# Two attention layers over 32 head pairs with a gated output

A Trainium2 kernel in raw Bass, and a series of changes to it. Each change is traced through the code, then its result is given.

Two batches and two layers form four segments of eight head pairs, so the tensor, vector, scalar and sync engines walk 32 pairs of eight key tiles, partly in Fori loops and partly unrolled. For each pair the tensor engine computes the products for score maxima one or two pairs ahead, beside the pair's scores and value products. The vector engine reduces the maxima and splits them into bfloat16 parts, and the scalar engine takes exponentials and copies the sums out of PSUM. The sync engine moves operand rows through DRAM scratch into two-slot buffers, gpsimd does parts of the normalisation, bias and division, and EXTRA places projections and transposes for other segments at fixed steps. The ordering between engines, and much of the ordering within one, comes from counted semaphores.

## The inputs

The reference program's inputs, by name, type and shape:

~~~text
L0_attn_x: float32 [2, 1024, 128]
L0_attn_Wq: float32 [128, 128]
L0_attn_bq: float32 [128]
L0_attn_Wk: float32 [128, 128]
L0_attn_bk: float32 [128]
L0_attn_Wv: float32 [128, 128]
L0_attn_bv: float32 [128]
L0_attn_Wo: float32 [128, 128]
L0_attn_bo: float32 [128]
L0_ffn_Wq: float32 [128, 128]
L0_ffn_bq: float32 [128]
L0_ffn_Wk: float32 [128, 128]
L0_ffn_bk: float32 [128]
L0_ffn_Wv: float32 [128, 128]
L0_ffn_bv: float32 [128]
L0_ffn_Wp: float32 [128, 128]
L0_ffn_bp: float32 [128]
L0_ffn_Wr: float32 [15, 128]
L0_ffn_br: float32 [15]
L0_ffn_Ws: float32 [2, 128]
L0_ffn_bs: float32 [2]
L0_ffn_temperature: float32 [16, 1, 1]
L0_ffn_query_embedding: float32 [16, 1, 8]
~~~

## The kernel

This version passes the check below. Parts that the changes do not touch are left out, as marked.

~~~python
import concourse.bass as bass
from concourse import mybir
from contextlib import ExitStack
F32 = mybir.dt.float32
BF16 = mybir.dt.bfloat16
ALU = mybir.AluOpType
ACT = mybir.ActivationFunctionType
AX = mybir.AxisListType
B, S, D, H = 2, 1024, 128, 16
DH = D // H
TILES = S // 128
HALF = 512
PAIRS = H // 2
SEGMENTS = 2 * B
ALL_PAIRS = SEGMENTS * PAIRS
NG = H - 1
TOP = 3
EPS = 1e-5
COMBOS = 6
CROWS = COMBOS * DH
MROWS = 3 * DH
MAIN_PARTS = {"q": (0, 0, 1), "k": (1, 0, 0)}
VROW = DH + 1
VPAIR = 2 * TILES * VROW
AHEAD = 4
FIRST_STEPS = (2, 1, 2, 1, 2, 1, 2, 1)
W_COLS = {}
# ... lines 28 to 32 left out
W_WIDTH = _at
COLS = ["bq1", "bk1", "bq2", "bk2", "qe", "temp"]
R_COLS = {}
# ... lines 36 to 39 left out
R_WIDTH = _at
OUTW = D + NG + 2
EXTRA = {}
def _plan():
    def put(at, kind, g, n):
        EXTRA[at] = (kind, g, n)
    for at, kind, n in (((1, 0), "t", 0), ((1, 1), "t", 1), ((1, 2), "q", 0), ((1, 3), "q", 1),
                        ((1, 6), "k", 0), ((1, 7), "k", 1), ((2, 0), "v", 0), ((2, 1), "v", 1)):
        put(at, kind, 1, n)
    for b in range(B):
        p = PAIRS * (b + 1) + 1
        for s, kind, n in ((1, "y", 0), (2, "y", 1), (8, "t", 0), (9, "t", 1), (10, "q", 0), (11, "q", 1),
                           (14, "n", 0), (15, "n", 1), (16, "k", 0), (17, "k", 1), (18, "v", 0), (19, "v", 1)):
            put((p + s // TILES, s % TILES), kind, b if kind == "y" else B + b, n)
    for n in range(3):
        put((ALL_PAIRS - 1, n + 1), "z", 0, n)
_plan()
SUMS_STEP, SUMS_AT = 6, [PAIRS, 2 * PAIRS, ALL_PAIRS - 2]
TURN_STEP = 5
def later(p, s, steps):
    return (p + (s + steps) // TILES, (s + steps) % TILES)
def extra_at(p, s):
    return [EXTRA[p, s]] if isinstance(p, int) and (p, s) in EXTRA else []
def extras_before(p, s=0):
    return sum(at < (p, s) for at in EXTRA)
def due(s, first=False):
    tiles = [s + AHEAD] if not first else range(sum(FIRST_STEPS[:s]), sum(FIRST_STEPS[:s + 1]))
    return [(1 + i // TILES, i % TILES) for i in tiles]
def moe_attention_program(nc, x, wmat, wcol, wrow, out, qc, kc, os_, rs_):
    ctx = ExitStack()
    with ctx:
        def sb(name, shape, dt=F32):
            return ctx.enter_context(nc.sbuf_tensor(name, shape, dt))
        def sem(name):
            return ctx.enter_context(nc.semaphore(name))
        X = sb("X", [128, B, TILES, D])
        W = sb("W", [128, W_WIDTH])
        C = sb("C", [128, len(COLS)])
        R = sb("R", [128, R_WIDTH])
        col = {n: C[:, i:i + 1] for i, n in enumerate(COLS)}
        w = {n: W[:, a:b] for n, (a, b) in W_COLS.items()}
        row = {n: R[:, a:b] for n, (a, b) in R_COLS.items()}
        qbias = sb("qbias", [128, 1])
        head_scale = sb("head_scale", [128, 1])
        soft = sb("soft", [128, 3])
        stats = sb("stats", [128, TILES, 6])
        mv = sb("mv", [128, TILES, 2])
        var = sb("var", [128, TILES])
# ... lines 88 to 91 left out
        XN = sb("XN", [128, TILES, D])
        XNT = sb("XNT", [128, S])
        QT = sb("QT", [128, S])
        QR = sb("QR", [128, S])
        KR = sb("KR", [128, S])
        QB = sb("QB", [128, 3, S], BF16)
        KB = sb("KB", [128, 3, S], BF16)
        SQ = sb("SQ", [128, S])
        N2 = sb("N2", [128, S])
        LN2 = sb("LN2", [128, S])
        Y = sb("Y", [128, S])
        VA = sb("VA", [128, ALL_PAIRS, VPAIR])
        STQ = sb("STQ", [128, 2, 2, S], BF16)
        STK = sb("STK", [128, 2, S], BF16)
        MXQ = sb("MXQ", [128, 2, 2, S], BF16)
        MXK = sb("MXK", [128, 2, S], BF16)
        VR = sb("VR", [128, 2, VPAIR])
        NM = sb("NM", [128, 2, 2 * TILES])
        NB = sb("NB", [2 * TILES, 2, 2, 128], BF16)
        PT = sb("PT", [128, 2, 4, HALF])
        E = sb("E", [128, 2, HALF])
        ON = sb("ON", [128, S])
        DEN = sb("DEN", [128, S])
        DC = sb("DC", [128, 128])
        RC = sb("RC", [128, 128])
        RDEN = sb("RDEN", [128, S])
        ONN = sb("ONN", [128, S])
        Z = sb("Z", [128, TILES, OUTW])
        GL = sb("GL", [128, TILES, NG + 2])
        GE = sb("GE", [128, TILES, NG + 2])
        GM = sb("GM", [128, 2, TILES])
        T8 = sb("T8", [128, TILES, 8])
        GS = sb("GS", [128, 2, TILES])
        GR = sb("GR", [128, 2, TILES])
        G3 = sb("G3", [128, 3, TILES])
        SW = sb("SW", [128, TILES, 2])
        gate = sb("gate", [128, TILES])
        ST = ctx.enter_context(nc.psum_tensor("ST", [128, 2, HALF], F32))
        MX = ctx.enter_context(nc.psum_tensor("MX", [128, 2, 2 * HALF], F32))
        PV = ctx.enter_context(nc.psum_tensor("PV", [128, HALF], F32))
        XB = ctx.enter_context(nc.psum_tensor("XB", [128, HALF], F32))
# ... lines 133 to 136 left out
        FIRST = [("t", 0), ("t", 1), ("q", 0), ("k", 0), ("q", 1), ("k", 1), ("v", 0), ("v", 1)]
        x_loaded = [sem(f"x_loaded{b}") for b in range(B)]
        w_loaded = sem("w_loaded")
        ones_ready = sem("ones_ready")
        fill_ready = sem("fill_ready")
        ld_first = sem("ld_first")
        scaled = sem("scaled")
# ... lines 144 to 155 left out
        xb_full = sem("xb_full")
        stats_dve, var_ready, ln_pool = sem("stats_dve"), sem("var_ready"), sem("ln_pool")
        xn_first, xn_ready = sem("xn_first"), sem("xn_ready")
        xnt_ready = sem("xnt_ready")
# ... lines 160 to 167 left out
        on_ready, last_dve = sem("on_ready"), sem("last_dve")
        biased, y_taken = sem("biased"), sem("y_taken")
        z_ready, z_taken = sem("z_ready"), sem("z_taken")
        g_dve, g_act, out_ready, out_stored = sem("g_dve"), sem("g_act"), sem("out_ready"), sem("out_stored")
        ITERATIONS = ALL_PAIRS // 2
        SPANS = [(0, 1), (1, 2), (2, 4), (4, 5), (5, 6), (6, 8), (8, 9), (9, 10), (10, 15), (15, 16)]
        def xb_use(p, s):
            return p + 1 + extras_before(p, s) + (s >= TURN_STEP)
        G_STEPS, G_BEFORE = 18, 5
        block = ctx.enter_context(nc.Block())
        def wait(eng, s, value):
            if not isinstance(value, int) or value > 0:
                eng.wait_ge(s, value)
        def store_main(eng, g, q=True):
            for c, part in enumerate(MAIN_PARTS["q" if q else "k"]):
                eng.dma_start((qc if q else kc)[c, D * g:D * (g + 1), :], QB[:, part, :] if q else KB[:, 2 - part, :])\
                   .then_inc(main_stored if g else first_main, 16)
        def store_rest(eng, g, q=True):
            scratch, B3 = (qc, QB) if q else (kc, KB)
            eng.dma_start(scratch[3:6, D * g:D * (g + 1), :].rearrange("c p t -> p c t"), B3[:, :, :])\
               .then_inc(rest_stored if g else first_rest, 16)
        MAIN, REST = 6 * 16, 2 * 16
        @block.sync
        def _(sp):
# ... lines 192 to 198 left out
            def load_max(p, u):
                for hh in range(2):
                    rows = slice(64 * hh, 64 * hh + MROWS)
                    sp.dma_start(MXQ[rows, u, hh, :], qc[0:3, bass.ds(DH * (2 * p + hh), DH), :]).then_inc(ld_mx[u], 16)
                    sp.dma_start(MXK[rows, u, :], kc[0:3, bass.ds(DH * (2 * p + hh), DH), :]).then_inc(ld_mx[u], 16)
            def load_scores(p, u):
                for hh in range(2):
                    sp.dma_start(STQ[64 * hh:64 * hh + CROWS, u, hh, :], qc[:, bass.ds(DH * (2 * p + hh), DH), :])\
                      .then_inc(ld_st[u], 16)
                    sp.dma_start(STK[64 * hh:64 * hh + CROWS, u, :], kc[:, bass.ds(DH * (2 * p + hh), DH), :])\
                      .then_inc(ld_st[u], 16)
                sp.dma_start(VR[:, u, :], VA[:, bass.ds(p, 1), :]).then_inc(ld_st[u], 16)
            def load_shift(u):
                for hh in range(2):
                    for part in range(2):
                        r = 64 * hh + CROWS + part
                        sp.dma_start(STQ[r:r + 1, u, hh, :], NB[TILES * hh:TILES * (hh + 1), u, part, :])\
                          .then_inc(ld_m[u], 16)
            def store_result(p, u):
                for hh in range(2):
                    for qh in range(2):
                        g = 2 * hh + qh
                        sp.dma_start(os_[bass.ds(2 * p + hh, 1), qh], E[32 * g:32 * g + VROW, u, :])\
                          .then_inc(e_store[u], 16)
            def pair(p, u, first=False, left=3):
# ... lines 224 to 233 left out
                if left >= 1:
                    sp.wait_ge(nm_ready, p + 2)
                    load_shift(1 - u)
            sp.wait_ge(fill_ready, 2)
            for part, q_there, k_there in ((0, q_first, k_first), (1, q_second, k_second)):
                for kind, there in (("q", q_there), ("k", k_there)):
# ... lines 240 to 253 left out
            load_max(1, 1)
            sp.wait_ge(fill_ready, 4)
            sp.wait_ge(q_third, 1)
            store_rest(sp, 0)
# ... lines 258 to 277 left out
            for left in (2, 1, 0):
                p = ALL_PAIRS - 1 - left
                pair(p, p % 2, left=left)
            sp.wait_ge(evac, ALL_PAIRS)
            store_result(ALL_PAIRS - 1, 1)
            for b in range(B):
# ... lines 284 to 288 left out
            for u in range(2):
                sp.wait_ge(e_store[u], ALL_PAIRS // 2 * 64)
        @block.tensor
        def _(pe):
            def maxima(pm, u, qt, it):
                if qt == 0 and isinstance(pm, int) and pm == 0:
                    pe.wait_ge(ld_first, 12 * 16)
                elif qt == 0:
                    pe.wait_ge(ld_mx[u], 64 * (it + u))
                for hh in range(2):
                    wait(pe, mx_taken, 2 * TILES * pm + 2 * qt + hh - 1)
                    for kh in range(2):
                        here = slice(kh * HALF, (kh + 1) * HALF)
                        last = nc.tensor.matmul(MX[:, hh, here], MXQ[:, u, hh, qt * 128:(qt + 1) * 128],
                                                MXK[:, u, here], start=True, stop=True)
                    last.then_inc(mx_ready, 1)
            bank_use = [None]
            def wait_bank(turned):
                if bank_use[0] is None:
                    wait(pe, nm_ready, turned)
                    return
                kind, g, n = bank_use[0]
# ... lines 311 to 314 left out
                else:
                    reader = {"t": xnt_ready, "q": q_rest, "k": k_rest, "v": v_ready, "y": y_taken, "z": z_taken}
                    pe.wait_ge(reader[kind], 2 * g + n + 1)
                bank_use[0] = None
            def turn_maxima(pm, u):
                pe.wait_ge(mx_taken, 2 * TILES * pm + 2 * TILES)
                wait_bank(pm)
                nc.tensor.transpose(XB[0:2 * TILES, 0:128], NM[:, u, :], w["ident"]).then_inc(xb_full, 1)
            def scores(p, u, s, half):
                for hh in range(2):
                    j = 2 * half + hh
                    n = 4 * TILES * p + 4 * s + j
                    wait(pe, exp_done, n - 1)
                    nc.tensor.matmul(ST[:, j % 2, :], STK[:, u, s * 128:(s + 1) * 128],
                                     STQ[:, u, hh, half * HALF:(half + 1) * HALF],
                                     start=True, stop=True).then_inc(st_ready, 1)
            def values(p, u, s):
                pe.wait_ge(exp_done, 4 * TILES * p + 4 * s + 4)
                if s == 0:
                    wait(pe, evac, p)
                for j in range(4):
                    half, hh = j // 2, j % 2
                    g = 2 * hh + half
                    v = (hh * TILES + s) * VROW
                    last = nc.tensor.matmul(PV[32 * g:32 * g + VROW, :], VR[:, u, v:v + VROW],
                                            PT[:, s % 2, j, :], start=(s == 0), stop=(s == TILES - 1))
                last.then_inc(pv_done, 1)
            def pair(p, u, it, first=False, left=2):
                pe.wait_ge(ld_st[u], 80 * it + 80)
                pe.wait_ge(ld_m[u], 64 * it + 64)
                for s in range(TILES):
                    if s == TURN_STEP and left >= 1:
                        turn_maxima(p + 1, 1 - u)
                    scores(p, u, s, 0)
                    for i, (ahead, qt) in enumerate(due(s, first)):
                        if i == 1:
                            scores(p, u, s, 1)
                        if ahead <= left:
                            maxima(p + ahead, (u + ahead) % 2, qt, it + (u + ahead) // 2)
                    if len(due(s, first)) == 1:
                        scores(p, u, s, 1)
# ... lines 356 to 359 left out
                    for kind, g, n in extra_at(p, s):
                        wait_bank(min(p + 1 + (s >= TURN_STEP), ALL_PAIRS))
                        tile(kind, g, n, XB[:, :]).then_inc(xb_full, 1)
                        bank_use[0] = (kind, g, n)
            def body(it, first=False, last=False):
                pair(2 * it, 0, it, first, left=1 if last else 2)
                pair(2 * it + 1, 1, it, left=0 if last else 2)
            def tile(kind, g, n, to):
# ... lines 368 to 394 left out
                else:
                    pe.wait_ge(on_ready, B + g + 1)
                    for t in range(3 * n, min(3 * n + 3, TILES)):
                        last = nc.tensor.matmul(to[:, t % 3 * OUTW:(t % 3 + 1) * OUTW],
                                                ONN[:, t * 128:(t + 1) * 128], w["p2"], start=True, stop=True)
                return last
            pe.wait_ge(w_loaded, 48)
            pe.wait_ge(scaled, 2)
            for kind, n in FIRST:
                tile(kind, 0, n, first_bank[kind, n]).then_inc(first_full, 1)
            for qt in range(TILES):
                maxima(0, 0, qt, 0)
            turn_maxima(0, 0)
            pe.wait_ge(pv_zero, 1)
            for lo, hi in SPANS:
                if hi - lo == 1:
                    body(lo, first=lo == 0, last=hi == ITERATIONS)
                else:
                    wait_bank(2 * lo + 1)
                    with pe.Fori(lo, hi) as it:
                        body(it)
            values(ALL_PAIRS - 1, 1, TILES - 1)
            pe.wait_ge(exp_done, 4 * TILES * ALL_PAIRS)
            for n in range(3):
                tile("z", 1, n, last_bank[n]).then_inc(z_ready, 1)
        @block.scalar
        def _(act):
            def pair(p, u, it, first=False):
                for s in range(TILES):
                    step = TILES * p + s
                    for j in range(4):
                        n = 4 * step + j
                        act.wait_ge(st_ready, n + 1)
                        if j == 0:
                            wait(act, pv_done, step - 1)
                        nc.scalar.activation(PT[:, s % 2, j, :], ST[:, j % 2, :], ACT.Exp).then_inc(exp_done, 1)
                        if s == 1 and j == 1 and not first:
                            copy_out(p, 1 - u, 64 * (it - 1 + u))
                    for name, g, n in act_extras.pop((p, s), []) if isinstance(p, int) else []:
                        act_extra(name, g, n, p, s)
            def copy_out(pairs, u, stored):
                act.wait_ge(pv_done, TILES * pairs)
                wait(act, e_store[u], stored)
                nc.scalar.copy(E[:, u, :], PV[:, :]).then_inc(evac, 1)
            def body(it, first=False):
                pair(2 * it, 0, it, first)
                pair(2 * it + 1, 1, it)
            def act_extra(name, g, n, p, s, full=None):
# ... lines 443 to 453 left out
                elif name in ("q", "k"):
                    if n == 0 and g == 1:
                        act.wait_ge(first_main, MAIN)
                        act.wait_ge(first_rest, REST)
                    elif n == 0 and g > 1:
                        act.wait_ge(main_stored, MAIN * (g - 1))
                        act.wait_ge(rest_stored, REST * (g - 1))
# ... lines 461 to 485 left out
            def gates(b):
                act.wait_ge(g_dve, G_STEPS * b + G_BEFORE)
                nc.scalar.activation(GE[:, :, :], GL[:, :, :], ACT.Exp).then_inc(g_act, 1)
            act.wait_ge(x_loaded[0], 16)
            act.wait_ge(ln_pool, 2)
            for t in range(TILES):
                nc.scalar.activation(XN[:, t, :], X[:, 0, t, :], ACT.Identity, bias=shift[:, t:t + 1],
                                     scale=rstd[:, t:t + 1]).then_inc(xn_first, 1)
            for full, (kind, n) in enumerate(FIRST):
                if kind in ("t", "q", "k"):
                    act_extra(kind, 0, n, None, None, full)
                if (kind, n) == ("k", 0):
                    act_extra("q second", 0, 0, None, None, full)
                if (kind, n) == ("k", 1):
                    for name, m in (("k second", 0), ("q second", 1), ("k second", 1)):
                        act_extra(name, 0, m, None, None, full)
            act.wait_ge(small_ready, 2)
            nc.scalar.activation(soft[:, 1:2], soft[:, 0:1], ACT.Exp, scale=-1.0).then_inc(small_act, 1)
            act.wait_ge(small_act, 1)
            nc.scalar.activation(soft[:, 2:3], soft[:, 1:2], ACT.Ln, bias=1.0).then_inc(small_act, 1)
            act_extras = {}
            for (p, s), (kind, g, n) in sorted(EXTRA.items()):
                after = later(p, s, 1)
                if kind in ("t", "q", "k", "n"):
                    act_extras.setdefault((p, s), []).append((kind, g, n))
                if kind == "k" or (kind == "q" and g < B):
                    act_extras.setdefault(after, []).append((kind + " second", g, n))
                if kind == "n" and n == 1:
                    act_extras.setdefault(after, []).append(("rsqrt", g, n))
                if kind == "z" and n == 2:
                    act_extras.setdefault(after, []).append(("gates", g, n))
            for lo, hi in SPANS:
                if hi - lo == 1:
                    body(lo, first=lo == 0)
                else:
                    with act.Fori(lo, hi) as it:
                        body(it)
            assert not act_extras
            copy_out(ALL_PAIRS, 1, 64 * (ALL_PAIRS // 2 - 1))
            gates(1)
        @block.vector
        def _(dve):
            def maximum(pm, u, qt):
                for hh in range(2):
                    dve.wait_ge(mx_ready, 2 * TILES * pm + 2 * qt + hh + 1)
                    c = hh * TILES + qt
                    nc.vector.tensor_reduce(NM[:, u, c:c + 1], MX[:, hh, :], AX.X, ALU.max, negate=True)\
                      .then_inc(mx_taken, 1)
            def split_maxima(pm, u, stored, use):
                dve.wait_ge(xb_full, use + 1)
                wait(dve, ld_m[u], stored)
                nc.vector.tensor_copy(NB[:, u, 0, :], XB[0:2 * TILES, 0:128]).then_inc(nm_first, 1)
                dve.wait_ge(nm_first, pm + 1)
                nc.vector.tensor_tensor(NB[:, u, 1, :], XB[0:2 * TILES, 0:128], NB[:, u, 0, :], ALU.subtract)\
                  .then_inc(nm_ready, 1)
            def pair(p, u, it, extras, left=2, first=False):
                for s in range(TILES):
                    if s == TURN_STEP and left >= 1:
                        split_maxima(p + 1, 1 - u, 64 * (it + u), p + 1 + extras)
                    for ahead, qt in due(s, first):
                        if ahead <= left:
                            maximum(p + ahead, (u + ahead) % 2, qt)
                    for kind, g, n in norm_steps.get((p, s), []) if isinstance(p, int) else []:
                        if kind == "stats":
                            token_stats(g, g - B, n)
                        else:
                            norm(g)
                    if s == SUMS_STEP and isinstance(p, int) and p in SUMS_AT:
                        reciprocals(SUMS_AT.index(p))
                    for kind, g, n in extra_at(p, s):
                        use = xb_use(p, s)
                        extras += 1
                        if kind in ("q", "k", "v", "y", "z"):
                            dve_extra(kind, g, n, XB[:, :], use)
                        if kind == "z" and n == 2:
                            gates(0)
            def body(it, extras, first=False, last=False):
                pair(2 * it, 0, it, extras, left=1 if last else 2, first=first)
                if isinstance(it, int):
                    extras = extras_before(2 * it + 1)
                pair(2 * it + 1, 1, it, extras, left=0 if last else 2)
            def dve_extra(kind, g, n, src, use=None, full=None):
                layer = 1 if g < B else 2
                here = slice(n * HALF, (n + 1) * HALF)
                if kind in ("q", "k"):
                    if kind == "q" and layer == 2:
                        return
                    dve.wait_ge(q_first if kind == "q" else k_first, 2 * g + n + 1)
                    rest, part = (QR, QB[:, 0, here]) if kind == "q" else (KR, KB[:, 2, here])
                    bias = qbias[:, :] if kind == "q" else col[f"bk{layer}"]
                    nc.vector.scalar_tensor_tensor(rest[:, here], src, bias, part, ALU.add, ALU.subtract)\
                      .then_inc(q_rest if kind == "q" else k_rest, 1)
                    return
                if full is None:
                    dve.wait_ge(xb_full, use + 1)
                else:
                    dve.wait_ge(first_full, full + 1)
                if kind == "v":
                    for t in range(4):
                        where = VA[:, PAIRS * g:PAIRS * (g + 1), :]\
                            .rearrange("p j (e k d) -> p j e k d", e=2, k=TILES)[:, :, :, 4 * n + t, 0:DH]\
                            .rearrange("p j e d -> p (j e) d")
                        last = nc.vector.tensor_tensor(
                            where, src[:, t * 128:(t + 1) * 128].rearrange("p (h d) -> p h d", d=DH),
                            row[f"bv{layer}"].rearrange("p (h d) -> p h d", d=DH), ALU.add)
                    last.then_inc(v_ready, 1)
                elif kind == "y":
                    dve.wait_ge(biased, g + 1)
                    Xh = X[:, g, 4 * n:4 * n + 4, :].rearrange("p t c -> p (t c)")
                    nc.vector.tensor_tensor(Xh, src, Xh, ALU.add).then_inc(y_taken, 1)
                elif kind == "z":
                    take_z(n, src)
            def take_z(n, src):
                m = min(3, TILES - 3 * n)
                return nc.vector.tensor_copy(Z[:, 3 * n:3 * n + m, :],
                                             src[:, 0:m * OUTW].rearrange("p (t c) -> p t c", t=m))\
                         .then_inc(z_taken, 1)
            def token_stats(g, b, n):
                if g >= B:
                    dve.wait_ge(y_taken, 2 * b + n + 1)
                for t in range(4 * n, 4 * n + 4):
                    last = nc.vector.bn_stats(stats[:, t, :], X[:, b, t, :])
                last.then_inc(stats_dve, 1)
            def norm(g):
                wait(dve, ln_pool, 2 * g)
                dve.wait_ge(stats_dve, 3 * g + 2)
                for t in range(TILES):
                    last = nc.vector.bn_aggr(mv[:, t, :], stats[:, t, :])
                last.then_inc(stats_dve, 1)
                dve.wait_ge(stats_dve, 3 * g + 3)
                nc.vector.tensor_scalar(var[:, :], mv[:, :, 1], EPS, None, ALU.add).then_inc(var_ready, 1)
                nc.vector.tensor_scalar(neg_mean[:, :], mv[:, :, 0], -1.0, None, ALU.mult).then_inc(var_ready, 1)
            def reciprocals(e):
                dve.wait_ge(dc_loaded, 16 * e + 16)
                nc.vector.reciprocal(RC[:, :], DC[:, :]).then_inc(dc_ready, 1)
            def gates(b):
                steps = [0]
                def then(ins):
                    steps[0] += 1
                    ins.then_inc(g_dve, 1)
                    dve.wait_ge(g_dve, G_STEPS * b + steps[0])
                if b == 1:
                    for n in range(3):
                        dve.wait_ge(z_ready, n + 1)
                        take_z(n, last_bank[n])
                dve.wait_ge(z_taken, 3 * b + 3)
                then(nc.vector.tensor_tensor(GL[:, :, :], Z[:, :, D:OUTW],
                                             row["brs"].unsqueeze(1).to_broadcast([128, TILES, NG + 2]), ALU.add))
                part = [slice(0, NG), slice(NG, NG + 2)]
                for i in range(2):
                    then(nc.vector.tensor_reduce(GM[:, i, :], GL[:, :, part[i]], AX.X, ALU.max))
                for i in range(2):
                    n = part[i].stop - part[i].start
                    then(nc.vector.tensor_tensor(GL[:, :, part[i]], GL[:, :, part[i]],
                                                 GM[:, i, :].unsqueeze(2).to_broadcast([128, TILES, n]),
                                                 ALU.subtract))
                assert steps[0] == G_BEFORE
                dve.wait_ge(g_act, b + 1)
                for t in range(TILES):
                    last = nc.vector.max(T8[:, t, :], GE[:, t, 0:NG])
                then(last)
                for i in range(2):
                    then(nc.vector.tensor_reduce(GS[:, i, :], GE[:, :, part[i]], AX.X, ALU.add))
                then(nc.vector.reciprocal(GR[:, :, :], GS[:, :, :]))
                then(nc.vector.tensor_reduce(G3[:, 0, :], T8[:, :, 0:TOP], AX.X, ALU.add))
                then(nc.vector.tensor_tensor(G3[:, 0, :], G3[:, 0, :], GR[:, 0, :], ALU.mult))
                then(nc.vector.tensor_tensor(SW[:, :, :], GE[:, :, part[1]],
                                             GR[:, 1, :].unsqueeze(2).to_broadcast([128, TILES, 2]), ALU.mult))
                then(nc.vector.tensor_tensor(G3[:, 1, :], SW[:, :, 0], SW[:, :, 1], ALU.add))
                then(nc.vector.tensor_tensor(G3[:, 1, :], G3[:, 1, :], SW[:, :, 0], ALU.mult))
                then(nc.vector.tensor_tensor(G3[:, 2, :], G3[:, 0, :], SW[:, :, 1], ALU.mult))
                then(nc.vector.tensor_scalar(G3[:, 1, :], G3[:, 1, :], 2.0, None, ALU.mult))
                then(nc.vector.tensor_scalar(G3[:, 2, :], G3[:, 2, :], 2.0 * TOP, None, ALU.mult))
                then(nc.vector.tensor_tensor(gate[:, :], G3[:, 1, :], G3[:, 2, :], ALU.add))
                dve.wait_ge(biased, B + b + 1)
                for t in range(TILES):
                    last = nc.vector.scalar_tensor_tensor(X[:, b, t, :], Z[:, t, 0:D], gate[:, t:t + 1],
                                                          X[:, b, t, :], ALU.mult, ALU.add)
                last.then_inc(out_ready, 1)
                assert steps[0] == G_STEPS, steps[0]
            for tile in (MXQ, MXK):
                nc.vector.memset(tile[:].bitcast(F32), 0.0).then_inc(fill_ready, 1)
            nc.vector.memset(half_neg[:, :], -0.5).then_inc(small_ready, 1)
            dve.wait_ge(x_loaded[0], 16)
            for n in range(2):
                token_stats(0, 0, n)
            norm(0)
            nc.vector.memset(STK[:, :, :], 1.0).then_inc(fill_ready, 1)
            dve.wait_ge(w_loaded, 48)
            nc.vector.tensor_scalar(w["q1"], w["q1"], DH ** -0.5, None, ALU.mult).then_inc(scaled, 1)
            nc.vector.tensor_scalar(qbias[:, :], col["bq1"], DH ** -0.5, None, ALU.mult).then_inc(scaled, 1)
            dve.wait_ge(scaled, 2)
            nc.vector.scalar_tensor_tensor(soft[:, 0:1], col["temp"], -1.0, col["temp"], ALU.mult, ALU.max)\
              .then_inc(small_ready, 1)
            for full, (kind, n) in enumerate(FIRST):
                if kind in ("q", "k"):
                    dve_extra(kind, 0, n, first_bank[kind, n], full=full)
            dve.wait_ge(ones_ready, 1)
            for full, (kind, n) in enumerate(FIRST):
                if kind == "v":
                    dve_extra(kind, 0, n, first_bank[kind, n], full=full)
            nc.vector.memset(STQ[:].bitcast(F32), 0.0).then_inc(fill_ready, 1)
            for qt in range(TILES):
                maximum(0, 0, qt)
            split_maxima(0, 0, 0, 0)
            nc.vector.memset(PV[:, :], 0.0).then_inc(pv_zero, 1)
            dve.wait_ge(small_act, 2)
            nc.vector.scalar_tensor_tensor(head_scale[:, :], col["temp"], 0.0, soft[:, 2:3], ALU.max, ALU.add)\
              .then_inc(small_ready, 1)
            dve.wait_ge(small_ready, 3)
            nc.vector.tensor_scalar(head_scale[:, :], head_scale[:, :], DH ** -0.5, None, ALU.mult)\
              .then_inc(small_ready, 1)
            dve.wait_ge(x_loaded[1], 16)
            for n in range(2):
                token_stats(1, 1, n)
            norm(1)
            norm_steps = {}
            for (p, s), (kind, g, n) in EXTRA.items():
                if kind == "y":
                    norm_steps.setdefault(later(p, s, 1), []).append(("stats", g + B, n))
                if kind == "y" and n == 1:
                    norm_steps.setdefault(later(p, s, 2), []).append(("norm", g + B, n))
            for lo, hi in SPANS:
                extras = extras_before(2 * lo)
                if hi - lo == 1:
                    body(lo, extras, first=lo == 0, last=hi == ITERATIONS)
                else:
                    with dve.Fori(lo, hi) as it:
                        body(it, extras)
            dve.wait_ge(on_loaded, 3 * 32 + 64)
            nc.vector.reciprocal(RDEN[:, :], DEN[:, :]).then_inc(last_dve, 1)
            dve.wait_ge(last_dve, 1)
            nc.vector.tensor_tensor(ONN[:, :], ON[:, :], RDEN[:, :], ALU.mult).then_inc(on_ready, 1)
            gates(1)
        @block.gpsimd
        def _(pool):
            nc.gpsimd.memset(VA[:, :, :], 1.0).then_inc(ones_ready, 1)
            def norm(g, b):
                pool.wait_ge(var_ready, 2 * g + 1)
                if g == 1:
                    pool.wait_ge(xn_first, TILES)
                elif g > 1:
                    pool.wait_ge(xn_ready, g - 1)
                nc.gpsimd.tensor_tensor(rstd[:, :], var[:, :], half_neg[:, :], ALU.pow).then_inc(ln_pool, 1)
                pool.wait_ge(ln_pool, 2 * g + 1)
                pool.wait_ge(var_ready, 2 * g + 2)
                nc.gpsimd.tensor_tensor(shift[:, :], neg_mean[:, :], rstd[:, :], ALU.mult).then_inc(ln_pool, 1)
                if g == 0:
                    return
                pool.wait_ge(ln_pool, 2 * g + 2)
                wait(pool, xnt_ready, 2 * g)
                for t in range(TILES):
                    last = nc.gpsimd.tensor_scalar(XN[:, t, :], X[:, b, t, :], rstd[:, t:t + 1],
                                                   shift[:, t:t + 1], ALU.mult, ALU.add)
                last.then_inc(xn_ready, 1)
            def third(g, layer):
                if layer == 1:
                    pool.wait_ge(q_second, 2 * g + 2)
                    nc.gpsimd.tensor_tensor(QB[:, 2, :], QR[:, :], QB[:, 1, :], ALU.subtract).then_inc(q_third, 1)
                pool.wait_ge(k_second, 2 * g + 2)
                nc.gpsimd.tensor_tensor(KB[:, 0, :], KR[:, :], KB[:, 1, :], ALU.subtract).then_inc(k_third, 1)
            def store(g, q):
                store_main(pool, g, q)
                store_rest(pool, g, q)
            def queries2(g):
                k = [9 * (g - B)]
                def then(ins):
                    k[0] += 1
                    ins.then_inc(q_pool, 1)
                    pool.wait_ge(q_pool, k[0])
# ... lines 756 to 767 left out
            def add_bias(b, layer):
                if layer == 1 and b == 0:
                    pool.wait_ge(xn_first, TILES)
                else:
                    pool.wait_ge(xn_ready, B * (layer - 1) + b)
                nc.gpsimd.tensor_tensor(X[:, b], X[:, b], row["bo1" if layer == 1 else "bp"].unsqueeze(1)
                                        .to_broadcast([128, TILES, D]), ALU.add).then_inc(biased, 1)
            def reload(e):
                for u in range(2):
                    pool.wait_ge(e_store[u], 256 * e + 256)
                wait(pool, on_ready, e)
                for qh in range(2):
                    here = slice(qh * HALF, (qh + 1) * HALF)
                    src = os_[H * e:H * (e + 1), qh]
                    pool.dma_start(ON[:, here], src[:, 0:DH, :]).then_inc(on_loaded, 16)
                    if e == SEGMENTS - 1:
                        pool.dma_start(DEN[:, here], src[:, DH:VROW, :].to_broadcast([H, DH, HALF]))\
                            .then_inc(on_loaded, 16)
            def divide(e):
                heads = slice(H * e, H * (e + 1))
                pool.dma_start(DC[:, :], os_[heads, :, DH, :].rearrange("h a (k n) -> (h a) k n", n=128))\
                    .then_inc(dc_loaded, 16)
                pool.wait_ge(dc_ready, e + 1)
                pool.dma_start(rs_[heads].rearrange("h (k n) -> (h k) n", n=128), RC[:, :]).then_inc(rc_stored, 16)
                pool.wait_ge(rc_stored, 16 * e + 16)
                pool.dma_start(RDEN[:, :], rs_[heads].unsqueeze(1).to_broadcast([H, DH, S])).then_inc(r_loaded, 16)
                pool.wait_ge(r_loaded, 16 * e + 16)
                pool.wait_ge(on_loaded, 32 * e + 32)
                nc.gpsimd.tensor_tensor(ONN[:, :], ON[:, :], RDEN[:, :], ALU.mult).then_inc(on_ready, 1)
            norm(0, 0)
            pool.wait_ge(w_loaded, 48)
            third(0, 1)
            norm(1, 1)
            for b in range(B):
                add_bias(b, 1)
# ... lines 803 to 807 left out
            for b in range(B):
                reload(b)
                divide(b)
                norm(B + b, b)
                add_bias(b, 2)
                queries2(B + b)
# ... lines 814 to 820 left out
_INS = ["x", "wmat", "wcol", "wrow"]
def kernel(**inputs):
    import numpy as np
    import concourse.bacc as bacc
    from concourse.bass_utils import run_bass_kernel_spmd
    a = {n: np.asarray(v) for n, v in inputs.items()}
    L1 = {n: a["L0_attn_" + n] for n in ("x", "Wq", "bq", "Wk", "bk", "Wv", "bv", "Wo", "bo")}
    L2 = {n: a["L0_ffn_" + n] for n in ("Wq", "bq", "Wk", "bk", "Wv", "bv", "Wp", "bp", "Wr", "br", "Ws", "bs",
# ... lines 829 to 844 left out
    args = [nc.dram_tensor(n, arrays[n].shape, F32, kind="ExternalInput").ap() for n in _INS]
    args.append(nc.dram_tensor("out", (B * S, D), F32, kind="ExternalOutput").ap())
    args.append(nc.dram_tensor("q_parts", (COMBOS, SEGMENTS * D, S), BF16).ap())
    args.append(nc.dram_tensor("k_parts", (COMBOS, SEGMENTS * D, S), BF16).ap())
    args.append(nc.dram_tensor("head_sums", (SEGMENTS * H, 2, VROW, HALF), F32).ap())
    args.append(nc.dram_tensor("reciprocals", (SEGMENTS * H, S), F32).ap())
    moe_attention_program(nc, *args)
    r = run_bass_kernel_spmd(nc, [arrays], core_ids=[0])
    return np.asarray(r.results[0]["out"]).reshape(B, S, D)
~~~

## The check

Each version is built for the chip and then run in the instruction-level simulator with its race detector on. The run must end, and the outputs must be finite and agree with the reference within bounds. A version can fail by a data race (a PSUM bank conflict among them), a semaphore race, a deadlock, NaN or inf, wrong values, a read of memory that it has not written, or a refusal by the build. The simulator fills memory that was never written with NaN and refuses most reads of bytes that still belong to an earlier tile.

## Change 1, to the kernel above

~~~diff
--- before.py
+++ after.py
@@ -545,11 +545,6 @@
                     for ahead, qt in due(s, first):
                         if ahead <= left:
                             maximum(p + ahead, (u + ahead) % 2, qt)
-                    for kind, g, n in norm_steps.get((p, s), []) if isinstance(p, int) else []:
-                        if kind == "stats":
-                            token_stats(g, g - B, n)
-                        else:
-                            norm(g)
                     if s == SUMS_STEP and isinstance(p, int) and p in SUMS_AT:
                         reciprocals(SUMS_AT.index(p))
                     for kind, g, n in extra_at(p, s):
~~~

The change removes from the vector engine's pair the loop that looked up norm_steps at each step and called token_stats or norm, while norm_steps is still built. Two things are to be checked: whether var_ready still reaches every count that the gpsimd norm waits for at g = 2 and 3, and whether var and neg_mean hold the second layer's statistics when rstd and shift are computed from them.

The vector engine's norm raises var_ready twice per call. The calls that remain are norm(0) and norm(1), ahead of its pairs, so var_ready ends at 4. The gpsimd engine runs reload(0), divide(0) and then norm(2, 0), which opens with pool.wait_ge(var_ready, 2 * g + 1), a wait for 5. The dictionary norm_steps lists norm for g = 2 at p = 9, s = 4, but the vector engine never looks it up, so 5 is out of reach.

The gpsimd lines that compute rstd and shift for g = 2 stand behind that wait. At this point var and neg_mean still hold group 1, and nothing reads them again, so no stale value escapes; the run stops instead.

The XN writes of norm(2, 0) never happen. xn_ready was raised once, by norm(1, 1), and stays at 1, while the second layer's XN, due for ("t", 2, 0) at p = 10, s = 0, is marked by count 2. Vector work cannot release gpsimd: reciprocals(1) itself needs dc_loaded 32 from divide(1), behind the parked norm. This is a deadlock.

Verdict: it deadlocks.

Result: the version deadlocked.

~~~text
DeadlockException: Deadlock detected!
simulate(): machine quiescent with 38 timeline(s) still parked — deadlock:
  core 0 I-2607: parked on DeviceAcquire { device: Engine { engine: PE, component: WAIT_STAGE }, role: OTHER, parts: DeviceParts { mask: 65535, mode: 0 } }
  core 0 I-2607: parked on SemWait { wait: SyncWait { sync_type: semaphore, id: 132, ant_name: Some("xn_ready"), wait_mode: sem_ge_imm, wait_value: Some(2), wait_reg: None }, receive_overhead_ns: 29 }
  core 0 I-2608: parked on DeviceAcquire { device: Engine { engine: PE, component: WAIT_STAGE }, role: OTHER, parts: DeviceParts { mask: 65535, mode: 0 } }
  core 0 I-2609: parked on DeviceAcquire { device: Engine { engine: PE, component: WAIT_STAGE }, role: OTHER, parts: DeviceParts { mask: 65535, mode: 0 } }
[cut]
~~~

## Change 2, to the kernel above

~~~diff
--- before.py
+++ after.py
@@ -54,10 +54,8 @@
     for n in range(3):
         put((ALL_PAIRS - 1, n + 1), "z", 0, n)
 _plan()
-SUMS_STEP, SUMS_AT = 6, [PAIRS, 2 * PAIRS, ALL_PAIRS - 2]
+SUMS_STEP, SUMS_AT = 3, [PAIRS, 2 * PAIRS, ALL_PAIRS - 2]
 TURN_STEP = 5
-def later(p, s, steps):
-    return (p + (s + steps) // TILES, (s + steps) % TILES)
 def extra_at(p, s):
     return [EXTRA[p, s]] if isinstance(p, int) and (p, s) in EXTRA else []
 def extras_before(p, s=0):
@@ -505,7 +503,7 @@
             nc.scalar.activation(soft[:, 2:3], soft[:, 1:2], ACT.Ln, bias=1.0).then_inc(small_act, 1)
             act_extras = {}
             for (p, s), (kind, g, n) in sorted(EXTRA.items()):
-                after = later(p, s, 1)
+                after = (p + (s + 1) // TILES, (s + 1) % TILES)
                 if kind in ("t", "q", "k", "n"):
                     act_extras.setdefault((p, s), []).append((kind, g, n))
                 if kind == "k" or (kind == "q" and g < B):
@@ -545,11 +543,6 @@
                     for ahead, qt in due(s, first):
                         if ahead <= left:
                             maximum(p + ahead, (u + ahead) % 2, qt)
-                    for kind, g, n in norm_steps.get((p, s), []) if isinstance(p, int) else []:
-                        if kind == "stats":
-                            token_stats(g, g - B, n)
-                        else:
-                            norm(g)
                     if s == SUMS_STEP and isinstance(p, int) and p in SUMS_AT:
                         reciprocals(SUMS_AT.index(p))
                     for kind, g, n in extra_at(p, s):
@@ -557,6 +550,8 @@
                         extras += 1
                         if kind in ("q", "k", "v", "y", "z"):
                             dve_extra(kind, g, n, XB[:, :], use)
+                        if kind == "y" and n == 1:
+                            norm(g + B, g)
                         if kind == "z" and n == 2:
                             gates(0)
             def body(it, extras, first=False, last=False):
@@ -600,19 +595,18 @@
                 return nc.vector.tensor_copy(Z[:, 3 * n:3 * n + m, :],
                                              src[:, 0:m * OUTW].rearrange("p (t c) -> p t c", t=m))\
                          .then_inc(z_taken, 1)
-            def token_stats(g, b, n):
+            def norm(g, b):
+                wait(dve, ln_pool, 2 * g)
                 if g >= B:
-                    dve.wait_ge(y_taken, 2 * b + n + 1)
-                for t in range(4 * n, 4 * n + 4):
+                    dve.wait_ge(y_taken, 2 * b + 2)
+                for t in range(TILES):
                     last = nc.vector.bn_stats(stats[:, t, :], X[:, b, t, :])
                 last.then_inc(stats_dve, 1)
-            def norm(g):
-                wait(dve, ln_pool, 2 * g)
-                dve.wait_ge(stats_dve, 3 * g + 2)
+                dve.wait_ge(stats_dve, 2 * g + 1)
                 for t in range(TILES):
                     last = nc.vector.bn_aggr(mv[:, t, :], stats[:, t, :])
                 last.then_inc(stats_dve, 1)
-                dve.wait_ge(stats_dve, 3 * g + 3)
+                dve.wait_ge(stats_dve, 2 * g + 2)
                 nc.vector.tensor_scalar(var[:, :], mv[:, :, 1], EPS, None, ALU.add).then_inc(var_ready, 1)
                 nc.vector.tensor_scalar(neg_mean[:, :], mv[:, :, 0], -1.0, None, ALU.mult).then_inc(var_ready, 1)
             def reciprocals(e):
@@ -667,9 +661,7 @@
                 nc.vector.memset(tile[:].bitcast(F32), 0.0).then_inc(fill_ready, 1)
             nc.vector.memset(half_neg[:, :], -0.5).then_inc(small_ready, 1)
             dve.wait_ge(x_loaded[0], 16)
-            for n in range(2):
-                token_stats(0, 0, n)
-            norm(0)
+            norm(0, 0)
             nc.vector.memset(STK[:, :, :], 1.0).then_inc(fill_ready, 1)
             dve.wait_ge(w_loaded, 48)
             nc.vector.tensor_scalar(w["q1"], w["q1"], DH ** -0.5, None, ALU.mult).then_inc(scaled, 1)
@@ -696,15 +688,7 @@
             nc.vector.tensor_scalar(head_scale[:, :], head_scale[:, :], DH ** -0.5, None, ALU.mult)\
               .then_inc(small_ready, 1)
             dve.wait_ge(x_loaded[1], 16)
-            for n in range(2):
-                token_stats(1, 1, n)
-            norm(1)
-            norm_steps = {}
-            for (p, s), (kind, g, n) in EXTRA.items():
-                if kind == "y":
-                    norm_steps.setdefault(later(p, s, 1), []).append(("stats", g + B, n))
-                if kind == "y" and n == 1:
-                    norm_steps.setdefault(later(p, s, 2), []).append(("norm", g + B, n))
+            norm(1, 1)
             for lo, hi in SPANS:
                 extras = extras_before(2 * lo)
                 if hi - lo == 1:
~~~

The change merges token_stats into the vector engine's norm, runs it right after the second "y" extra with two stats_dve increments per group, and moves SUMS_STEP from 6 to 3. Two things are to be checked: whether dc_loaded can reach 16 * e + 16 without vector work placed after reciprocals(e), and whether each stats_dve wait in norm covers the writes to stats and mv read next.

With SUMS_STEP = 3, reciprocals(0) stands at p = 8, s = 3, behind maximum(9, 1, 7) and ahead of maximum(10, 0, 0) and the split of pair 9. The tensor engine feeds that maximum after scores(8, 0, 3, 0), which wait for the exponentials of s = 2; the scalar engine issues those after copy_out(8, 1, ...), so pair 7 is already going into E. After pair(31) the one store_result that the sync engine has left is store_result(ALL_PAIRS - 1, 1), so pair(p) stores pair p - 1, ahead of its closing sp.wait_ge(nm_ready, p + 2). Both e_store slots reach 256 and divide(0) loads DC. At p = 16 the maximum is (17, 1, 7) and the count 512; e = 2 at p = 30 needs pairs 16 to 23.

norm raises stats_dve on the last bn_stats and the last bn_aggr. Group g starts from an awaited 2 * g, so 2 * g + 1 needs the former and 2 * g + 2 the latter. y_taken 2 * b + 2 covers both halves of X, and ln_pool 2 * g covers gpsimd's reads of var and neg_mean.

Verdict: it passes the check.

Result: the version passed the check.

## Change 3, on top of change 2

~~~diff
--- before.py
+++ after.py
@@ -676,9 +676,10 @@
             for full, (kind, n) in enumerate(FIRST):
                 if kind == "v":
                     dve_extra(kind, 0, n, first_bank[kind, n], full=full)
-            nc.vector.memset(STQ[:].bitcast(F32), 0.0).then_inc(fill_ready, 1)
             for qt in range(TILES):
                 maximum(0, 0, qt)
+                if qt == 0:
+                    nc.vector.memset(STQ[:].bitcast(F32), 0.0).then_inc(fill_ready, 1)
             split_maxima(0, 0, 0, 0)
             nc.vector.memset(PV[:, :], 0.0).then_inc(pv_zero, 1)
             dve.wait_ge(small_act, 2)
~~~

The change moves the zeroing memset of STQ from before the first vector maxima loop to just after maximum(0, 0, 0). Two things are to be checked: whether mx_ready reaches the counts of maximum(0, 0, 0) without any sync-engine DMA issued after the fill_ready wait for 4, and whether every DMA write into STQ comes after the memset has completed.

maximum(0, 0, 0) waits for mx_ready 1 and 2. The tensor engine raises them in maxima(0, 0, 0, 0), which waits for ld_first at 12 * 16; its mx_taken values are -1 and 0, which wait skips. MAIN_PARTS names three parts for q and three for k, and two heads make 12 copies. The sync engine's loop over parts 0 and 1 and both kinds stands between its fill_ready waits for 2 and 4. Count 2 comes from the memsets of MXQ and MXK, and STK makes 3, all ahead of the maxima. The first maximum therefore completes without the STQ memset, which then issues.

load_scores reads all six planes of qc, and planes 3 to 5 of segment 0 come from store_rest(sp, 0), printed behind sp.wait_ge(fill_ready, 4). The fourth increment is attached to the STQ memset itself, so it fires on completion. load_shift for pair 0 copies NB, which split_maxima(0, 0, 0, 0) writes later than the memset on the vector engine's in-order queue. Both DMA writers of STQ follow the zeroing.

Verdict: it passes the check.

Result: the version passed the check.

## Change 4, to the kernel above

~~~diff
--- before.py
+++ after.py
@@ -612,7 +612,7 @@
                 for t in range(TILES):
                     last = nc.vector.bn_aggr(mv[:, t, :], stats[:, t, :])
                 last.then_inc(stats_dve, 1)
-                dve.wait_ge(stats_dve, 3 * g + 3)
+                dve.wait_ge(stats_dve, 2 * g + 2)
                 nc.vector.tensor_scalar(var[:, :], mv[:, :, 1], EPS, None, ALU.add).then_inc(var_ready, 1)
                 nc.vector.tensor_scalar(neg_mean[:, :], mv[:, :, 0], -1.0, None, ALU.mult).then_inc(var_ready, 1)
             def reciprocals(e):
~~~

The change lowers the stats_dve count awaited in the vector engine's norm, between bn_aggr and the tensor_scalar operations, from 3 * g + 3 to 2 * g + 2. Two things are to be checked: whether the new count can be reached only once the last bn_aggr of group g has written mv, and whether the tensor_scalar writes of var and neg_mean follow the previous group's gpsimd reads.

Before norm(0), two token_stats calls each raise stats_dve once, so the count is 2, and norm waits for exactly that with dve.wait_ge(stats_dve, 3 * g + 2). The eight bn_aggr then write mv, and the last one raises the count to 3. The changed wait asks for 2 * g + 2, which is 2 at g = 0: it is met before any bn_aggr has run. The tensor_scalar that writes var reads mv[:, :, 1] directly behind them with no order on their writes, from t = 0 on. For later groups the wait falls short of the last bn_aggr by g + 1.

The writes of var and neg_mean are protected: norm begins with wait(dve, ln_pool, 2 * g), and ln_pool reaches 2 * g only after gpsimd's rstd and shift of group g - 1, the readers of both tiles. At g = 0 there is no earlier reader.

Sharing the engine does not repair the read of mv. The Trainium skill, on VectorE, says the drain between two vector operations does not make a same-engine read after write safe. The read of mv is a data race.

Verdict: it fails with a data race.

Result: the version failed with a data race.

~~~text
RaceCondition: Single-core race (core 0)
READ(mv) without proper synchronization with prior op WRITE(mv) which is DVE instruction #12, but this READ is only synchronized with DVE instructions through #11.
Prior Instruction I-7292 : DVE BNStatsAggregate wait:S[stats_dve]>=2 out=[dt.float32@mv_set:[[16, 128], [1, 2]]] in=[dt.float32@stats_set:[[48, 128], [1, 6]]] 
Current Instruction I-7301 : DVE TensorScalarPtr wait:S[stats_dve]>=2 out=[dt.float32@var_set:[[8, 128], [1, 8]]] in=[dt.float32@mv_set+1:[[16, 128], [2, 8]], 0.00001] op0=AluOpType.add reverse0=False op1=AluOpType.bypass reverse1=False apply_transpose=False is_tensor_scalar_addr=False is_scalar_tensor_tensor=False is_tensor_tensor_scan=False negate_second_output=False  update:S[var_ready]++1
~~~

## Change 5, to the kernel above

~~~diff
--- before.py
+++ after.py
@@ -684,9 +684,10 @@
             for full, (kind, n) in enumerate(FIRST):
                 if kind == "v":
                     dve_extra(kind, 0, n, first_bank[kind, n], full=full)
-            nc.vector.memset(STQ[:].bitcast(F32), 0.0).then_inc(fill_ready, 1)
             for qt in range(TILES):
                 maximum(0, 0, qt)
+                if qt == 0:
+                    nc.vector.memset(STQ[:].bitcast(F32), 0.0).then_inc(fill_ready, 1)
             split_maxima(0, 0, 0, 0)
             nc.vector.memset(PV[:, :], 0.0).then_inc(pv_zero, 1)
             dve.wait_ge(small_act, 2)
~~~

The change issues the memset that zeroes STQ inside the first maxima loop, after the qt == 0 call of maximum, instead of ahead of the loop. Two things are to be checked: whether load_scores and load_shift write STQ only after the memset that brings fill_ready to 4, and whether the matmuls behind maximum(0, 0, 0) depend on nothing the sync engine issues after its wait for that count.

Four increments of fill_ready are printed, on the vector engine's memsets of MXQ, MXK, STK and, last, STQ. The sync engine waits for 4 and then issues store_rest(sp, 0), which writes planes 3 to 5 of qc for segment 0. load_scores reads every plane of qc, so its writes to STQ come behind that wait. load_shift for pair 0 reads NB, filled by split_maxima(0, 0, 0, 0) after the whole maxima loop; the Trainium skill, on PSUM, states that the VectorE queue is strict FIFO, so the memset precedes it. No DMA reaches STQ before the zeros.

maxima(0, 0, 0, 0) reads slot 0 of MXQ and MXK and writes MX. Its waits are ld_first at 192 and mx_taken at -1 and 0, of which the last two are skipped. 192 is 12 copies of 16: six main parts in MAIN_PARTS for two heads, served by the sync engine's loop over parts and kinds that runs between fill_ready 2 and fill_ready 4. So mx_ready reaches 1 and 2 while fill_ready is still 3, the vector engine passes maximum(0, 0, 0), and the memset issues.

Verdict: it passes the check.

Result: the version passed the check.

## Change 6, on top of change 3

~~~diff
--- before.py
+++ after.py
@@ -606,7 +606,7 @@
                 for t in range(TILES):
                     last = nc.vector.bn_aggr(mv[:, t, :], stats[:, t, :])
                 last.then_inc(stats_dve, 1)
-                dve.wait_ge(stats_dve, 2 * g + 2)
+                dve.wait_ge(stats_dve, 3 * g + 3)
                 nc.vector.tensor_scalar(var[:, :], mv[:, :, 1], EPS, None, ALU.add).then_inc(var_ready, 1)
                 nc.vector.tensor_scalar(neg_mean[:, :], mv[:, :, 0], -1.0, None, ALU.mult).then_inc(var_ready, 1)
             def reciprocals(e):
~~~

The change raises the stats_dve count that the merged norm awaits after its bn_aggr loop from 2 * g + 2 to 3 * g + 3. Two things are to be checked: whether the stats_dve increments issued before that wait add up to 3 * g + 3 for every g, starting at g = 0, and whether var_ready reaches the counts that the gpsimd norm awaits.

In the version it starts from, norm raises stats_dve twice: on the last bn_stats and on the last bn_aggr. In norm(0, 0) the first makes 1, which dve.wait_ge(stats_dve, 2 * g + 1) accepts, and the second makes 2. The changed line waits for 3 * g + 3, which is 3. The next increment belongs to norm(1, 1), behind this wait on the same engine, so the vector engine parks on stats_dve with the count at 2. Group 1 would also stop, at 4 of 6, but g = 0 is met first.

var_ready is raised by the two tensor_scalar lines behind that wait and stays at 0. The gpsimd norm(0, 0) opens with a wait for var_ready 1, so ln_pool stays at 0. The scalar engine's act.wait_ge(ln_pool, 2) stands ahead of its first XN write and of its FIRST loop. None of these engines can raise stats_dve, and the vector engine cannot reach its own next increment. The run deadlocks near its start.

Verdict: it deadlocks.

Result: the version deadlocked.

~~~text
DeadlockException: Deadlock detected!
simulate(): machine quiescent with 28 timeline(s) still parked — deadlock:
  core 0 I-5022: parked on SemWait { wait: SyncWait { sync_type: semaphore, id: 130, ant_name: Some("ln_pool"), wait_mode: sem_ge_imm, wait_value: Some(2), wait_reg: None }, receive_overhead_ns: 8 }
  core 0 I-5023: parked on DeviceAcquire { device: Engine { engine: Activation, component: WAIT_STAGE }, role: OTHER, parts: DeviceParts { mask: 65535, mode: 0 } }
  core 0 I-5024: parked on DeviceAcquire { device: Engine { engine: Activation, component: WAIT_STAGE }, role: OTHER, parts: DeviceParts { mask: 65535, mode: 0 } }
  core 0 I-5025: parked on DeviceAcquire { device: Engine { engine: Activation, component: WAIT_STAGE }, role: OTHER, parts: DeviceParts { mask: 65535, mode: 0 } }
[cut]
~~~
